# A change to a kernel

A Trainium2 kernel in raw Bass. Each change is traced through the code before it is run; then its result is given, and at the end why.

## The inputs

From the reference program:

~~~python
kernel_name = 'mk_adaln_d1_jaxref_r8_27b5dc'
~~~

The reference program's inputs, by name, type and shape:

~~~text
L0_attn_x: float32 [2, 2048, 256]
L0_attn_Wq: float32 [256, 256]
L0_attn_bq: float32 [256]
L0_attn_Wk: float32 [256, 256]
L0_attn_bk: float32 [256]
L0_attn_Wv: float32 [256, 256]
L0_attn_bv: float32 [256]
L0_attn_Wg: float32 [256, 256]
L0_attn_bg: float32 [256]
L0_attn_Wo: float32 [256, 256]
L0_attn_bo: float32 [256]
L0_ffn_W_up: float32 [1024, 256]
L0_ffn_W_gate: float32 [1024, 256]
L0_ffn_W_down: float32 [256, 1024]
L0_c: float32 [2, 256]
L0_wmod: float32 [256, 1536]
~~~

## The kernel

This version passes the check below. Parts that the changes do not touch are left out, as marked.

~~~python
import numpy as np
import concourse.bass as bass
from concourse import mybir
from contextlib import ExitStack
F32 = mybir.dt.float32
F16 = mybir.dt.float16
ALU = mybir.AluOpType
ACT = mybir.ActivationFunctionType
P = 128
B, T, D = 2, 2048, 256
H = 16
DK = D // H
CS = 64
E = 1024
DC = D // P
EC = E // P
TILES = 2
GT = TILES * P
CH = GT // CS
# ... lines 20 to 25 stand in the diff
LN_EPS = 1e-5
Q_EPS = 1e-8
DEN_EPS = 1e-6
S_N = 2.0 ** 5
S_W = 2.0 ** 10
S_O = 2.0 ** 4
S_H = 2.0 ** -7
S_QKVG = S_N * S_W
# ... lines 34 to 48 left out
    return rope, mask, np.eye(P, dtype=np.float32)
def block_kernel(nc, x, w_attn, w_out, b_attn, b_out, w_up, w_gate, w_down, c_t, w_mod,
                 rope_t, mask_t, ident_t, batch_t, out):
    ctx = ExitStack()
    with ctx:
        def sb(name, shape, dt=F32):
            return ctx.enter_context(nc.sbuf_tensor(name, shape, dt))
        def sem(name):
            return ctx.enter_context(nc.semaphore(name))
# ... lines 58 to 64 left out
        wa32 = sb("wa32", [P, DC, 4 * D])
        wo32 = sb("wo32", [P, DC, D])
        wf32 = sb("wf32", [P, 3, DC * E])
        ba = sb("ba", [1, 4 * D])
        bo_rows = sb("bo_rows", [P, D])
        ones = sb("ones", [1, P])
        mean_mat = sb("mean_mat", [P, P])
        shift = sb("shift", [P, DC, B, 4])
        sa_rows = sb("sa_rows", [P, DC, 2, B, 32])
        ca_scale = sb("ca_scale", [P, DC, B])
        cb_scale = sb("cb_scale", [P, DC, B])
        sb_shift = sb("sb_shift", [P, DC, B])
        gates = sb("gates", [B, 2 * D])
        gate_sign = sb("gate_sign", [B, 2 * D])
        gate_abs = sb("gate_abs", [B, 2 * D])
        gb_scaled = sb("gb_scaled", [P, B, D])
        bo_scaled = sb("bo_scaled", [P, D])
        wa_hi = sb("wa_hi", [P, B, DC, 4 * D], F16)
        wa_lo = sb("wa_lo", [P, B, DC, 4 * D], F16)
        wo_hi = sb("wo_hi", [P, B, DC, D], F16)
        wo_lo = sb("wo_lo", [P, B, DC, D], F16)
        bias_a = sb("bias_a", [P, 4 * D], F16)
        bias_o = sb("bias_o", [P, D], F16)
        pick_a = sb("pick_a", [P, B, P], F16)
        pick_o = sb("pick_o", [P, B, P], F16)
        abs_sums = sb("abs_sums", [P, 3, ABS_CUTS])
        scale3 = sb("scale3", [P, 3])
# ... lines 92 to 98 stand in the diff
        w_down3 = w3[:, 2, :].rearrange("p (e d) -> p e d", e=EC)
        minus_half = sb("minus_half", [P, TILES])
        x_in = sb("x_in", [P, 2, TILES, D])
# ... lines 102 to 107 left out
        n1 = sb("n1", [P, TILES, D])
# ... lines 109 to 123 left out
        o_lo = sb("o_lo", [P, DC, GT], F16)
        x1 = sb("x1", [P, 2, TILES, D])
        n2 = sb("n2", [P, TILES, D])
        h2 = sb("h2", [P, DC, GT])
        h2_hi = sb("h2_hi", [P, DC, GT], F16)
        h2_lo = sb("h2_lo", [P, DC, GT], F16)
        hid = sb("hid", [P, PAIRS, 2, GT])
        hid_hi = sb("hid_hi", [P, 2, EC, GT], F16)
# ... lines 132 to 138 stand in the diff
        ps_gate = [bank[1][:, :].rearrange("p (e t) -> p e t", e=2), bank[3][:, :].rearrange("p (e t) -> p e t", e=2)]
        ps_tr = bank[4][:, :].rearrange("p (c t) -> p c t", c=DC)
        ps_qk = bank[5]
        ps_vg = bank[6]
        ps_kv = bank[7][:, 0:2 * VW].rearrange("p (h v) -> p h v", h=2)
        ps_num = [bank[7][:, 0:2 * VW].rearrange("p (h v) -> p h v", h=2),
                  bank[5][:, 0:2 * VW].rearrange("p (h v) -> p h v", h=2)]
        ps_y = bank[5][:, :].rearrange("p (s d) -> p s d", s=TILES)
        ps_mod = bank[7][:, 0:4 * DC * B].rearrange("p (c b n) -> p c b n", c=DC, b=B)
        ps_gates = [bank[2], bank[3]]
        ps_y2 = bank[6][:, :].rearrange("p (s d) -> p s d", s=TILES)
        s_c, s_ident, s_ba, s_mask, s_batch, s_wmod_a, s_wmod_b, s_wa, s_wo = [
            sem(f"{n}_loaded") for n in ("c", "ident", "b_attn", "mask", "batch_rows", "wmod_a", "wmod_b", "w_attn", "w_out")]
        s_wf = [sem(f"w_ffn{m}_loaded") for m in range(3)]
        x_loaded = [sem(f"x_loaded{i}") for i in range(2)]
        xr_loaded = [sem(f"xr_loaded{i}") for i in range(2)]
        rope_loaded = [sem(f"rope_loaded{i}") for i in range(2)]
        stored = [sem(f"stored{i}") for i in range(2)]
        c_tanh, silu_made = sem("c_tanh"), sem("silu_made")
        mod_cols, gate_rows, shift_made, sa_made = sem("mod_cols"), sem("gate_rows"), sem("shift_made"), sem("sa_made")
        ca_made, second_made, gates_spread = sem("ca_made"), sem("second_made"), sem("gates_spread")
        gates_part, gates_made = sem("gates_part"), sem("gates_made")
        bias_sum, bias_hi, bias_lo = sem("bias_sum"), sem("bias_hi"), sem("bias_lo")
        wa_hi_made, wa_lo_made, wo_scl, wo_hi_made, wo_lo_made = [
            sem(n) for n in ("wa_hi_made", "wa_lo_made", "wo_scl", "wo_hi_made", "wo_lo_made")]
        bo_scl, bo_hi_made, bo_lo_made = sem("bo_scl"), sem("bo_hi_made"), sem("bo_lo_made")
# ... lines 165 to 171 stand in the diff
        ln_var = [sem(f"ln{i}_var_scaled") for i in (1, 2)]
        ln_rstd = [sem(f"ln{i}_rstd") for i in (1, 2)]
        ln_done = [sem(f"ln{i}_normalised") for i in (1, 2)]
        n1_turned, n1_hi_made, n1_lo_made = sem("n1_turned"), sem("n1_hi_made"), sem("n1_lo_made")
        qk_projected, vg_projected = sem("qk_projected"), sem("vg_projected")
        rope_multiplied, rope_added, neg_made, exp_made, qk_made = [
            sem(n) for n in ("rope_multiplied", "rope_added", "neg_made", "exp_made", "qk_made")]
        v_copied, gate_made = sem("v_copied"), sem("gate_made")
        q_turned, q_copied = sem("q_turned"), sem("q_copied")
        kv_summed, kv_masked, state_made = sem("kv_summed"), sem("kv_masked"), sem("state_made")
        num_made, den_made, rden_made, num_gated, o_made = [
            sem(n) for n in ("num_made", "den_made", "rden_made", "num_gated", "o_made")]
        o_turned, o_hi_made, o_lo_made = sem("o_turned"), sem("o_hi_made"), sem("o_lo_made")
        y_made, x1_made = sem("y_made"), sem("x1_made")
        n2_turned, h2_made, h2_hi_made, h2_lo_made = [sem(n) for n in ("n2_turned", "h2_made", "h2_hi_made", "h2_lo_made")]
        up_made, gate_up_made, tanh_made, hid_part, hid_made, hid_hi_made, hid_lo_made = [
            sem(n) for n in ("up_made", "gate_up_made", "tanh_made", "hid_part", "hid_made", "hid_hi_made", "hid_lo_made")]
        y2_made, y2_gated, out_made = sem("y2_made"), sem("y2_gated"), sem("out_made")
# ... lines 190 to 192 left out
        def need(eng, semaphore, value):
            if not isinstance(value, int) or value > 0:
                eng.wait_ge(semaphore, value)
        def on(i, g):
            return not isinstance(i, int) or 0 <= g < GROUPS
        def upto(i, g):
            return 2 * i + g + 1 if not isinstance(i, int) else max(0, min(g + 1, GROUPS))
# ... lines 200 to 208 left out
        def _(sp):
            def load_x(i, g):
                need(sp, ln_done[0], TILES * upto(i, g - 2))
                sp.dma_start(x_in[:, g % 2], x_v[g % 2, i + g // 2]).then_inc(x_loaded[g % 2], 16)
            def load_rope(i, g):
                need(sp, rope_multiplied, TILES * upto(i, g - 2))
# ... lines 215 to 223 stand in the diff
            load_rope(0, 0)
            sp.dma_start(wmod[:, :, 2 * D:6 * D], wmod_v[:, :, 2 * D:6 * D]).then_inc(s_wmod_b, 16)
            load_x(0, 1)
            sp.dma_start(mask[:], mask_t).then_inc(s_mask, 16)
            sp.dma_start(batch_rows[:], batch_t).then_inc(s_batch, 16)
            sp.dma_start(wo32[:], w_out.rearrange("(c p) n -> p c n", p=P)).then_inc(s_wo, 16)
            sp.dma_start(bo_rows[:], b_out.broadcast_to([P, D])).then_inc(s_wo, 16)
            sp.dma_start(wf32[:, 0].rearrange("p (c e) -> p c e", c=DC), w_up.rearrange("(c p) e -> p c e", p=P)).then_inc(s_wf[0], 16)
            sp.dma_start(wf32[:, 1].rearrange("p (c e) -> p c e", c=DC), w_gate.rearrange("(c p) e -> p c e", p=P)).then_inc(s_wf[1], 16)
            sp.dma_start(wf32[:, 2].rearrange("p (e d) -> p e d", e=EC), w_down.rearrange("(e p) d -> p e d", p=P)).then_inc(s_wf[2], 16)
            def step(i, k):
# ... lines 235 to 249 left out
        def _(pool):
            nc.gpsimd.memset(ones[:], 1.0).then_inc(const_made, 1)
            nc.gpsimd.memset(mean_mat[:], 1.0 / (D * E)).then_inc(const_made, 1)
            nc.gpsimd.memset(minus_half[:], -0.5).then_inc(const_made, 1)
            nc.gpsimd.memset(pick_a[:], 0.0).then_inc(picks_zeroed, 1)
            nc.gpsimd.memset(pick_o[:], 0.0).then_inc(picks_zeroed, 1)
            nc.gpsimd.memset(state[:, :, CH - 1], 0.0).then_inc(const_made, 1)
            nc.gpsimd.memset(v_ext[:, :, :, :, P:VW], 1.0).then_inc(const_made, 1)
            pool.wait_ge(picks_zeroed, 2)
# ... lines 259 to 265 stand in the diff
                        n += 1
            pool.wait_ge(picks_made, n)
            def inverse_std(i, g, which):
# ... lines 269 to 274 stand in the diff
                    pool.wait_ge(kv_masked, CH * (upto(i, at) - 1) + c + 1)
                    nc.gpsimd.tensor_tensor(state[:, at % 2, c], state[:, at % 2, CH - 1], kv_m[:, c], ALU.add)\
# ... lines 277 to 280 left out
                def split_hidden(f, p):
                    pool.wait_ge(hid_hi_made, PAIRS * (upto(i, f) - 1) + p + 1)
                    nc.gpsimd.tensor_tensor(hid_lo[:, f % 2, 2 * p:2 * p + 2], hid[:, p],
                                            hid_hi[:, f % 2, 2 * p:2 * p + 2], ALU.subtract).then_inc(hid_lo_made, 1)
                def divide(s):
                    pool.wait_ge(num_gated, TILES * (upto(i, at) - 1) + s + 1)
                    nc.gpsimd.tensor_tensor(o[:, s].rearrange("p (h e) -> p h e", h=H),
                                            gated[:, s].rearrange("p (h e) -> p h e", h=H),
                                            rden[:, s].unsqueeze(2).broadcast_to([P, H, DK]), ALU.mult)\
# ... lines 290 to 297 stand in the diff
                    add_state(1)
                    add_state(2)
# ... lines 300 to 306 stand in the diff
                    need(pool, stored[dn % 2], 16 * (i + dn // 2))
                    nc.gpsimd.tensor_tensor(out_sb[:, dn % 2], y2g[:], x1[:, dn % 2], ALU.add).then_inc(out_made, 1)
# ... lines 309 to 319 left out
        def _(act):
            act.wait_ge(s_c, 16)
            nc.scalar.activation(c_th[:], c_sb[:], ACT.Tanh, scale=0.5).then_inc(c_tanh, 1)
            def sum_abs(m):
                act.wait_ge(s_wf[m], 16)
                width = DC * E // ABS_CUTS
                for q in range(ABS_CUTS):
                    need(act, abs_made, ABS_CUTS * m + q)
                    nc.scalar.activation(abs_junk[:, 0:width], wf32[:, m, width * q:width * (q + 1)], ACT.Abs,
                                         accum_out=abs_sums[:, m, q:q + 1]).then_inc(abs_made, 1)
            def setup(place):
                if place == "norm turned":
                    act.wait_ge(ca_made, 1)
                    act.wait_ge(s_wa, 16)
                    for c in range(DC):
                        nc.scalar.activation(wa_hi[:, 0, c], wa32[:, c], ACT.Copy, scale=ca_scale[:, c, 0:1])\
                          .then_inc(wa_hi_made, 1)
                    for half in range(2):
                        act.wait_ge(bias_sum, half + 1)
                        nc.scalar.activation(bias_a[:, 512 * half:512 * (half + 1)], bank[half][:], ACT.Copy, scale=S_W)\
                          .then_inc(bias_hi, 1)
                    for c in range(DC):
                        nc.scalar.activation(wa_hi[:, 1, c], wa32[:, c], ACT.Copy, scale=ca_scale[:, c, 1:2])\
# ... lines 343 to 357 stand in the diff
                    act.wait_ge(neg_made, TILES * (upto(i, pr) - 1) + s + 1)
                    nc.scalar.activation(neg[:, s], neg[:, s], ACT.Exp).then_inc(exp_made, 1)
                def values_and_gate(s):
                    n = TILES * (upto(i, pr) - 1) + s + 1
                    act.wait_ge(vg_projected, n)
                    nc.scalar.activation(v_ext[:, pr % 2, s, :, 0:P],
                                         ps_vg[:, 0:D].rearrange("p (h v) -> p h v", h=2), ACT.Copy,
                                         scale=S_O / S_QKVG).then_inc(v_copied, 1)
                    nc.scalar.activation(gate_t[:, pr % 2, s], ps_vg[:, D:2 * D], ACT.Tanh,
                                         scale=0.5 / S_QKVG).then_inc(gate_made, 1)
# ... lines 368 to 373 left out
                def hidden_high(f, p):
                    act.wait_ge(hid_made, PAIRS * (upto(i, f) - 1) + p + 1)
                    nc.scalar.activation(hid_hi[:, f % 2, 2 * p:2 * p + 2], hid[:, p], ACT.Copy)\
                      .then_inc(hid_hi_made, 1)
                if on(i, at):
                    act.wait_ge(q_turned, upto(i, at))
# ... lines 380 to 389 stand in the diff
                        nc.scalar.activation(h2[:, c], ps_tr[:, c], ACT.Identity,
                                             scale=cb_scale[:, c, ff % 2:ff % 2 + 1],
                                             bias=sb_shift[:, c, ff % 2:ff % 2 + 1]).then_inc(h2_made, 1)
                    act.wait_ge(h2_made, DC * upto(i, ff))
                    nc.scalar.activation(h2_hi[:], h2[:], ACT.Copy).then_inc(h2_hi_made, 1)
                if on(i, pr):
                    keys_exp(1)
# ... lines 397 to 405 stand in the diff
                if on(i, at):
                    act.wait_ge(o_turned, upto(i, at))
# ... lines 408 to 417 stand in the diff
                if on(i, nxt):
                    act.wait_ge(n1_turned, upto(i, nxt))
# ... lines 420 to 425 stand in the diff
        @block.vector
# ... lines 427 to 442 stand in the diff
                    dve.wait_ge(mod_cols, 1)
                    nc.vector.tensor_scalar(shift[:, :, :, 0:2], ps_mod[:, :, :, 0:2], 0.5, None, ALU.mult).then_inc(shift_made, 1)
                    dve.wait_ge(shift_made, 1)
                    nc.vector.tensor_scalar(ca_scale[:], shift[:, :, :, 1], 1.0, S_W, ALU.add, ALU.mult).then_inc(ca_made, 1)
                    for b in range(B):
                        nc.vector.tensor_copy(sa_rows[:, :, :, b], shift[:, :, b, 0:1].unsqueeze(3)
                                              .broadcast_to([P, DC, 2, 32])).then_inc(sa_made, 1)
# ... lines 450 to 462 stand in the diff
                    dve.wait_ge(gates_part, 1)
                    nc.vector.scalar_tensor_tensor(gate_abs[:], gate_sign[:], 1.0, bank[3][0:B, :], ALU.subtract, ALU.mult)\
                      .then_inc(gates_part, 1)
                    dve.wait_ge(gates_part, 2)
# ... lines 467 to 496 stand in the diff
                    dve.wait_ge(scale_made, 1)
                    nc.vector.tensor_scalar(thr[:, 0], scale3[:], 0.5, None, ALU.mult).then_inc(thr_made, 1)
                    nc.vector.tensor_scalar(thr[:, 1], scale3[:], -0.5, None, ALU.mult).then_inc(thr_made, 1)
# ... lines 500 to 511 stand in the diff
            def mean_var(i, g, which):
                for s in range(TILES):
                    nc.vector.bn_aggr(mv[:, which, s], stats[:, which, s]).then_inc(ln_mv[which], 1)
                dve.wait_ge(ln_mv[which], TILES * upto(i, g))
                nc.vector.tensor_scalar(var_s[:, which], mv[:, which, :, 1], LN_EPS, S_N ** -2, ALU.add, ALU.mult)\
                  .then_inc(ln_var[which], 1)
            def normalise(i, g, which, src, dst):
                dve.wait_ge(ln_rstd[which], upto(i, g))
                for s in range(TILES):
                    nc.vector.tensor_scalar(dst[:, s], src[:, s], mv[:, which, s, 0:1], rstd[:, which, s:s + 1],
                                            ALU.subtract, ALU.mult).then_inc(ln_done[which], 1)
            def step(i, k):
                nxt, pr, at, ff, dn = k + 1, k, k - 1, k - 2, k - 3
                def mask_state(c):
                    dve.wait_ge(kv_summed, CH * (upto(i, at) - 1) + c + 1)
                    nc.vector.tensor_tensor(kv_m[:, c], ps_kv, mask[:], ALU.mult).then_inc(kv_masked, 1)
                def rotate(s):
# ... lines 529 to 535 left out
                    nc.vector.tensor_tensor(neg[:, s].rearrange("p (h f u) -> p h f u", f=DK // 2, u=2), pairs[:, :, :, ::-1],
                                            rope[:, pr % 2, s, DK:2 * DK].rearrange("p (f u) -> p f u", u=2).unsqueeze(1)
                                            .broadcast_to([P, 2 * H, DK // 2, 2]), ALU.mult).then_inc(rope_multiplied, 1)
# ... lines 539 to 556 left out
                def gate_num(s):
# ... lines 558 to 561 left out
                    nc.vector.scalar_tensor_tensor(gated[:, s].rearrange("p (h e) -> p h e", h=2),
                                                   gate_t[:, at % 2, s].rearrange("p (h e) -> p h e", h=2), 1.0,
                                                   ps_num[s][:, :, 0:P], ALU.add, ALU.mult)
                    dve.wait_ge(den_made, n)
                    nc.vector.reciprocal(rden[:, s], den[:, s]).then_inc(num_gated, 1)
                if on(i, dn):
# ... lines 568 to 581 stand in the diff
                    negative(0)
                if on(i, at):
# ... lines 584 to 590 stand in the diff
                if on(i, at):
# ... lines 592 to 600 stand in the diff
                    nc.vector.tensor_tensor(h2_lo[:], h2[:], h2_hi[:], ALU.subtract).then_inc(h2_lo_made, 1)
                if on(i, dn):
                    dve.wait_ge(y2_made, upto(i, dn))
                    need(dve, out_made, upto(i, dn) - 1)
                    nc.vector.tensor_tensor(y2g[:], ps_y2, gb_scaled[:, dn % 2:dn % 2 + 1].broadcast_to([P, TILES, D]),
                                            ALU.mult).then_inc(y2_gated, 1)
                if on(i, at):
# ... lines 608 to 625 stand in the diff
                    dve.wait_ge(o_hi_made, upto(i, at))
                    nc.vector.tensor_tensor(o_lo[:], ps_tr, o_hi[:], ALU.subtract).then_inc(o_lo_made, 1)
                if on(i, ff):
                    silu_gate(ff, 2)
                if on(i, at):
# ... lines 631 to 633 left out
                    nc.vector.scalar_tensor_tensor(x1[:, at % 2], ps_y, 1.0 / S_Y, x_res[:, at % 2], ALU.mult, ALU.add)\
                      .then_inc(x1_made, 1)
                    dve.wait_ge(x1_made, upto(i, at))
                    tile_stats(i, at, 1, x1[:, at % 2])
                    dve.wait_ge(ln_stats[1], TILES * upto(i, at))
                if on(i, nxt):
                    dve.wait_ge(n1_hi_made, upto(i, nxt))
# ... lines 641 to 649 stand in the diff
            steps(dve, step)
        @block.tensor
        def _(pe):
            def mod_columns(kinds):
                for c in range(DC):
                    for n, which in kinds:
                        for kk in range(DC):
                            col = which * D + c * P
                            last = nc.tensor.matmul(ps_mod[:, c, :, n], wmod[:, kk, col:col + P], silu_c[:, kk],
# ... lines 659 to 668 stand in the diff
                    pe.wait_ge(const_made, 5)
                    for half in range(2):
                        cols = slice(512 * half, 512 * (half + 1))
                        for c in range(DC):
                            nc.tensor.matmul(bank[half][:], sa_rows[:, c].rearrange("p a b n -> p (a b n)"),
                                             wa32[:, c, cols], start=c == 0, stop=False)
                        nc.tensor.matmul(bank[half][:], ones[:], ba[:, cols], start=False, stop=True).then_inc(bias_sum, 1)
                    pe.wait_ge(picks_made, 4 * B)
                if place == "first projected":
                    pe.wait_ge(s_wmod_b, 16)
                    for kk in range(DC):
                        rhs = wmod[:, kk].rearrange("p (n d) -> p n d", n=6)[:, 2::3, :]
# ... lines 681 to 686 stand in the diff
                    pe.wait_ge(gates_made, 1)
# ... lines 688 to 694 stand in the diff
                    pe.wait_ge(wo_lo_made, B)
# ... lines 696 to 705 stand in the diff
                        last = nc.tensor.transpose(ps_tr[:, c, s * P:(s + 1) * P], src[:, s, c * P:(c + 1) * P], ident[:])
                return last
            def step(i, k):
                nxt, pr, at, ff, dn = k + 1, k, k - 1, k - 2, k - 3
                def project(s, cols, dst, b, sig, first):
                    toks = slice(s * P, (s + 1) * P)
                    if first:
                        pe.wait_ge(wa_lo_made, DC * (b + 1))
# ... lines 714 to 719 left out
                    nc.tensor.matmul(dst[:], pick_a[:, b], bias_a[:, cols], start=False, stop=True).then_inc(sig, 1)
                def project_qk(s):
                    if s == 0:
                        need(pe, x1_made, upto(i, pr - 2))
                        pe.wait_ge(n1_lo_made, upto(i, pr))
                    else:
                        pe.wait_ge(rope_multiplied, TILES * (upto(i, pr) - 1) + 1)
# ... lines 727 to 733 stand in the diff
                def sum_kv(c):
# ... lines 735 to 740 stand in the diff
                    for h in range(2):
# ... lines 742 to 770 left out
                def down(s):
                    if s == 0:
                        pe.wait_ge(hid_lo_made, PAIRS * upto(i, dn) - 1)
                        need(pe, gate_made, TILES * upto(i, pr - 1))
                    toks = slice(s * P, (s + 1) * P)
                    for e in range(EC):
                        if s == 0 and e == EC - 2:
                            pe.wait_ge(hid_lo_made, PAIRS * upto(i, dn))
                        nc.tensor.matmul(ps_y2[:, s], hid_hi[:, dn % 2, e, toks], w_down3[:, e], start=e == 0, stop=False)
                        last = nc.tensor.matmul(ps_y2[:, s], hid_lo[:, dn % 2, e, toks], w_down3[:, e],
# ... lines 781 to 783 left out
                if on(i, at):
                    pe.wait_ge(qk_made, TILES * upto(i, at))
# ... lines 786 to 791 stand in the diff
                    setup("first projected")
                if k == 3:
                    setup("before down")
                if on(i, at):
# ... lines 796 to 813 stand in the diff
                if k == 2:
# ... lines 815 to 831 stand in the diff
                if k == 1:
                    setup("before output")
                if on(i, at):
                    pe.wait_ge(o_lo_made, upto(i, at))
                    pe.wait_ge(num_gated, TILES * upto(i, at))
                    for s in range(TILES):
                        toks = slice(s * P, (s + 1) * P)
                        for c in range(DC):
                            nc.tensor.matmul(ps_y[:, s], o_hi[:, c, toks], wo_hi[:, at % 2, c], start=c == 0, stop=False)
                            nc.tensor.matmul(ps_y[:, s], o_hi[:, c, toks], wo_lo[:, at % 2, c], start=False, stop=False)
# ... lines 842 to 855 stand in the diff
def kernel(**inputs):
# ... lines 857 to 883 left out
~~~

## The check

Each version is built for the chip and then run in the instruction-level simulator with its race detector on. The run must end, and the outputs must be finite and agree with the reference within bounds. A version can fail by a data race, a semaphore race, a deadlock, NaN or inf, wrong values, a read of memory that it has not written, or a refusal by the build. The simulator fills memory that was never written with NaN and refuses most reads of bytes that still belong to an earlier tile.

## Change 1, to the kernel above

~~~diff
--- before.py
+++ after.py
@@ -20,6 +20,7 @@
 GROUPS = B * T // GT
 FIRST = 5
 ABS_CUTS = 2
+WARM_UP = 12
 PAIRS = EC // 2
 HH = P // DK
 VW = P + HH
@@ -92,7 +93,7 @@
         thr = sb("thr", [P, 2, 3])
         tanh_scale = sb("tanh_scale", [P, 1])
         prod3 = sb("prod3", [P, 2])
-        below = sb("below", [P, DC * E], F16)
+        ga_rows = sb("ga_rows", [P, B, D])
         w3 = sb("w3", [P, 3, DC * E], F16)
         w_up3 = w3[:, 0, :].rearrange("p (c e) -> p c e", c=DC)
         w_gate3 = w3[:, 1, :].rearrange("p (c e) -> p c e", c=DC)
@@ -132,7 +133,8 @@
         hid_lo = sb("hid_lo", [P, 2, EC, GT], F16)
         y2g = sb("y2g", [P, TILES, D])
         out_sb = sb("out_sb", [P, 2, TILES, D])
-        wo_scaled = x1[:, 0]
+        wo_scaled = [x1[:, b] for b in range(B)]
+        below = [hid_hi[:, 1].rearrange("p e t -> p (e t)"), hid_lo[:, 1].rearrange("p e t -> p (e t)")]
         abs_junk = hid[:, 0:2].rearrange("p a b c -> p (a b c)")
         bank = [ctx.enter_context(nc.psum_tensor(f"bank{i}", [P, 512], F32)) for i in range(8)]
         ps_up = [bank[0][:, :].rearrange("p (e t) -> p e t", e=2), bank[2][:, :].rearrange("p (e t) -> p e t", e=2)]
@@ -165,7 +167,7 @@
         abs_made, abs_added, scale_sum, scale_made, thr_made = [
             sem(n) for n in ("abs_made", "abs_added", "scale_sum", "scale_made", "thr_made")]
         below_made, ternary_made, gb_made = sem("below_made"), sem("ternary_made"), sem("gb_made")
-        const_made = sem("const_made")
+        const_made, ga_spread = sem("const_made"), sem("ga_spread")
         picks_zeroed, picks_made = sem("picks_zeroed"), sem("picks_made")
         ln_stats = [sem(f"ln{i}_stats") for i in (1, 2)]
         ln_mv = [sem(f"ln{i}_mean_var") for i in (1, 2)]
@@ -215,9 +217,9 @@
                 sp.dma_start(rope[:, g % 2], rope_t[i + g // 2].rearrange("p (s c) -> p s c", s=TILES))\
                   .then_inc(rope_loaded[g % 2], 16)
             sp.dma_start(c_sb[:], c_t.rearrange("(k p) b -> p k b", p=P)).then_inc(s_c, 16)
-            load_x(0, 0)
             wmod_v = w_mod.rearrange("(k p) n -> p k n", p=P)
             sp.dma_start(wmod[:, :, 0:2 * D], wmod_v[:, :, 0:2 * D]).then_inc(s_wmod_a, 16)
+            load_x(0, 0)
             sp.dma_start(ident[:], ident_t).then_inc(s_ident, 16)
             sp.dma_start(wa32[:], w_attn.rearrange("(c p) n -> p c n", p=P)).then_inc(s_wa, 16)
             sp.dma_start(ba[:], b_attn).then_inc(s_ba, 16)
@@ -259,7 +261,7 @@
             pool.wait_ge(const_made, 5)
             n = 0
             for b in range(B):
-                for pick, value, rows in ((pick_a, S_N, (32 * b, 64 + 32 * b)), (pick_o, S_O, (64 * b, 64 * b + 32))):
+                for pick, value, rows in ((pick_a, S_N, (32 * b, 64 + 32 * b)), (pick_o, 2 * S_O, (64 * b, 64 * b + 32))):
                     for row in rows:
                         need(pool, picks_made, n)
                         nc.gpsimd.memset(pick[row:row + 1, b, :], value).then_inc(picks_made, 1)
@@ -269,6 +271,21 @@
                 pool.wait_ge(ln_var[which], upto(i, g))
                 nc.gpsimd.tensor_tensor(rstd[:, which], var_s[:, which], minus_half[:], ALU.pow)\
                   .then_inc(ln_rstd[which], 1)
+            def less(m):
+                pool.wait_ge(thr_made, 4)
+                need(pool, ternary_made, m - 1)
+                nc.gpsimd.tensor_scalar(below[m % 2], wf32[:, m], thr[:, 1, m:m + 1], None, ALU.is_lt).then_inc(below_made, 1)
+            def setup(place):
+                if place == "output weights":
+                    pool.wait_ge(s_wo, 32)
+                    for b in range(B):
+                        pool.wait_ge(ga_spread, b + 1)
+                        nc.gpsimd.tensor_tensor(wo_scaled[b], wo32[:], ga_rows[:, b:b + 1].broadcast_to([P, DC, D]), ALU.mult)\
+                          .then_inc(wo_scl, 1)
+                if place == "output split":
+                    for b in range(B):
+                        pool.wait_ge(wo_hi_made, b + 1)
+                        nc.gpsimd.tensor_tensor(wo_lo[:, b], wo_scaled[b], wo_hi[:, b], ALU.subtract).then_inc(wo_lo_made, 1)
             def step(i, k):
                 nxt, pr, at, ff, dn = k + 1, k, k - 1, k - 2, k - 3
                 def add_state(c):
@@ -290,8 +307,12 @@
                       .then_inc(o_made, 1)
                 if on(i, at):
                     add_state(0)
+                if k == 1:
+                    setup("output weights")
                 if on(i, dn):
                     split_hidden(dn, PAIRS - 1)
+                if k == 0:
+                    inverse_std(i, nxt, 0)
                 if on(i, pr):
                     add_rope(0)
                 if on(i, at):
@@ -300,7 +321,13 @@
                     add_state(3)
                 if on(i, pr):
                     add_rope(1)
-                if on(i, nxt):
+                if k == 1:
+                    setup("output split")
+                    less(0)
+                    less(1)
+                if k == 2:
+                    less(2)
+                if on(i, nxt) and k != 0:
                     inverse_std(i, nxt, 0)
                 if on(i, dn):
                     pool.wait_ge(y2_gated, upto(i, dn))
@@ -343,15 +370,23 @@
                           .then_inc(wa_hi_made, 1)
                 if place == "first exp":
                     sum_abs(0)
-                if place == "first values":
+                if place == "sums":
+                    sum_abs(1)
+                    sum_abs(2)
+                if place == "output weights":
+                    for b in range(B):
+                        act.wait_ge(gates_spread, b + 1)
+                        nc.scalar.activation(ga_rows[:, b], ps_gates[b][:, 0:D], ACT.Copy, scale=0.25 * S_W).then_inc(ga_spread, 1)
+                if place == "output split":
                     for b in range(B):
                         act.wait_ge(wo_scl, b + 1)
-                        nc.scalar.activation(wo_hi[:, b], wo_scaled, ACT.Copy).then_inc(wo_hi_made, 1)
+                        nc.scalar.activation(wo_hi[:, b], wo_scaled[b], ACT.Copy).then_inc(wo_hi_made, 1)
                     act.wait_ge(bo_scl, 2)
                     nc.scalar.activation(bias_o[:], bo_scaled[:], ACT.Copy).then_inc(bo_hi_made, 1)
-                if place == "second values":
-                    sum_abs(1)
-                    sum_abs(2)
+                if place == "down gates":
+                    act.wait_ge(thr_made, 5)
+                    for b in range(B):
+                        nc.scalar.activation(gb_scaled[:, b], ps_gates[b][:, D:2 * D], ACT.Copy, scale=prod3[:, 1:2]).then_inc(gb_made, 1)
             def step(i, k):
                 nxt, pr, at, ff, dn = k + 1, k, k - 1, k - 2, k - 3
                 def keys_exp(s):
@@ -380,10 +415,16 @@
                     nc.scalar.activation(q_t[:], ps_tr, ACT.Copy).then_inc(q_copied, 1)
                 if on(i, dn):
                     hidden_high(dn, PAIRS - 1)
+                if k == 1:
+                    setup("output weights")
                 if on(i, pr):
                     keys_exp(0)
+                    if k < 3:
+                        values_and_gate(0)
                 if k == 0:
                     setup("first exp")
+                if k == 1:
+                    setup("down gates")
                 if on(i, ff):
                     act.wait_ge(n2_turned, upto(i, ff))
                     for c in range(DC):
@@ -397,9 +438,12 @@
                 if on(i, ff):
                     tanh_up(0)
                 if on(i, pr):
-                    values_and_gate(0)
-                if k == 0:
-                    setup("first values")
+                    if k < 3:
+                        values_and_gate(1)
+                    else:
+                        values_and_gate(0)
+                if k == 1:
+                    setup("output split")
                 if on(i, ff):
                     hidden_high(ff, 0)
                     tanh_up(1)
@@ -408,10 +452,8 @@
                     nc.scalar.activation(o_hi[:], ps_tr, ACT.Copy).then_inc(o_hi_made, 1)
                 if on(i, ff):
                     hidden_high(ff, 1)
-                if on(i, pr):
+                if on(i, pr) and k >= 3:
                     values_and_gate(1)
-                if k == 0:
-                    setup("second values")
                 if on(i, ff):
                     tanh_up(2)
                     hidden_high(ff, 2)
@@ -420,6 +462,8 @@
                     nc.scalar.activation(n1_hi[:], ps_tr, ACT.Copy).then_inc(n1_hi_made, 1)
                 if k == -1:
                     setup("norm turned")
+                if k == 0:
+                    setup("sums")
                 if on(i, ff):
                     tanh_up(3)
             steps(act, step)
@@ -427,16 +471,13 @@
         def _(dve):
             dve.wait_ge(c_tanh, 1)
             nc.vector.scalar_tensor_tensor(silu_c[:], c_th[:], 1.0, c_sb[:], ALU.add, ALU.mult).then_inc(silu_made, 1)
-            def weights_low(b):
-                for c in range(DC):
-                    dve.wait_ge(wa_hi_made, DC * b + c + 1)
-                    nc.vector.scalar_tensor_tensor(wa_lo[:, b, c], wa32[:, c], ca_scale[:, c, b:b + 1], wa_hi[:, b, c],
-                                                   ALU.mult, ALU.subtract).then_inc(wa_lo_made, 1)
+            def weights_low(b, c):
+                dve.wait_ge(wa_hi_made, DC * b + c + 1)
+                nc.vector.scalar_tensor_tensor(wa_lo[:, b, c], wa32[:, c], ca_scale[:, c, b:b + 1], wa_hi[:, b, c],
+                                               ALU.mult, ALU.subtract).then_inc(wa_lo_made, 1)
             def ternary(m):
-                need(dve, ternary_made, m)
-                nc.vector.tensor_scalar(below[:], wf32[:, m], thr[:, 1, m:m + 1], None, ALU.is_lt).then_inc(below_made, 1)
                 dve.wait_ge(below_made, m + 1)
-                nc.vector.scalar_tensor_tensor(w3[:, m], wf32[:, m], thr[:, 0, m:m + 1], below[:],
+                nc.vector.scalar_tensor_tensor(w3[:, m], wf32[:, m], thr[:, 0, m:m + 1], below[m % 2],
                                                ALU.is_gt, ALU.subtract).then_inc(ternary_made, 1)
             def setup(place):
                 if place == "normalised":
@@ -450,13 +491,14 @@
                 if place == "norm split":
                     dve.wait_ge(ca_made, 1)
                     dve.wait_ge(s_wa, 16)
-                    weights_low(0)
+                    for c in range(DC):
+                        weights_low(0, c)
+                if place == "bias":
                     for half in range(2):
                         cols = slice(512 * half, 512 * (half + 1))
                         dve.wait_ge(bias_hi, half + 1)
                         nc.vector.scalar_tensor_tensor(bias_a[64:P, cols], bank[half][64:P, :], S_W, bias_a[64:P, cols],
                                                        ALU.mult, ALU.subtract).then_inc(bias_lo, 1)
-                    weights_low(1)
                 if place == "first rotated":
                     dve.wait_ge(gate_rows, 1)
                     nc.vector.tensor_scalar(gate_sign[:], bank[3][0:B, :], 0.0, 2.0, ALU.is_ge, ALU.mult).then_inc(gates_part, 1)
@@ -467,30 +509,25 @@
                     nc.vector.tensor_scalar(gate_sign[:], gate_sign[:], 1.0, None, ALU.subtract).then_inc(gates_part, 1)
                     dve.wait_ge(gates_part, 3)
                     nc.vector.scalar_tensor_tensor(gates[:], gate_abs[:], 0.5, gate_sign[:], ALU.max, ALU.mult).then_inc(gates_made, 1)
+                if place == "second columns":
                     dve.wait_ge(mod_cols, 2)
                     nc.vector.tensor_scalar(cb_scale[:], ps_mod[:, :, :, 3], 0.5, 1.0, ALU.mult, ALU.add).then_inc(second_made, 1)
                     nc.vector.tensor_scalar(sb_shift[:], ps_mod[:, :, :, 2], 0.5 * S_N, None, ALU.mult).then_inc(second_made, 1)
-                if place == "second normalised":
-                    dve.wait_ge(gates_spread, B)
+                if place == "output bias":
+                    dve.wait_ge(ga_spread, B)
                     dve.wait_ge(s_wo, 32)
                     for b in range(B):
-                        need(dve, wo_lo_made, b)
-                        nc.vector.scalar_tensor_tensor(wo_scaled, wo32[:], 0.25 * S_W,
-                                                       ps_gates[b][:, 0:D].unsqueeze(1).broadcast_to([P, DC, D]),
-                                                       ALU.mult, ALU.mult).then_inc(wo_scl, 1)
                         r = slice(64 * b, 64 * b + 64)
-                        nc.vector.scalar_tensor_tensor(bo_scaled[r], bo_rows[r], 0.5 * S_W, ps_gates[b][r, 0:D],
-                                                       ALU.mult, ALU.mult).then_inc(bo_scl, 1)
-                        dve.wait_ge(wo_hi_made, b + 1)
-                        nc.vector.tensor_tensor(wo_lo[:, b], wo_scaled, wo_hi[:, b], ALU.subtract).then_inc(wo_lo_made, 1)
-                if place == "step 0":
-                    dve.wait_ge(s_mask, 16)
+                        nc.vector.tensor_tensor(bo_scaled[r], bo_rows[r], ga_rows[r, b], ALU.mult).then_inc(bo_scl, 1)
+                if place == "output bias low":
                     dve.wait_ge(bo_hi_made, 1)
                     for b in range(B):
                         r = slice(64 * b + 32, 64 * b + 64)
                         nc.vector.tensor_tensor(bias_o[r], bo_scaled[r], bias_o[r], ALU.subtract).then_inc(bo_lo_made, 1)
+                if place == "sums":
                     dve.wait_ge(abs_made, 3 * ABS_CUTS)
                     nc.vector.tensor_reduce(scale3[:], abs_sums[:], axis=mybir.AxisListType.X, op=ALU.add).then_inc(abs_added, 1)
+                    dve.wait_ge(s_mask, 16)
                 if place == "scales":
                     dve.wait_ge(scale_sum, 1)
                     nc.vector.tensor_scalar(scale3[:], bank[0][:, 0:3], Q_EPS, None, ALU.add).then_inc(scale_made, 1)
@@ -500,12 +537,8 @@
                     nc.vector.tensor_scalar(tanh_scale[:], scale3[:, 0:1], 0.5 / S_N, None, ALU.mult).then_inc(thr_made, 1)
                     nc.vector.tensor_tensor(prod3[:, 0:1], scale3[:, 0:1], scale3[:, 1:2], ALU.mult).then_inc(thr_made, 1)
                     dve.wait_ge(thr_made, 4)
-                    nc.vector.tensor_tensor(prod3[:, 1:2], prod3[:, 0:1], scale3[:, 2:3], ALU.mult).then_inc(thr_made, 1)
-                    dve.wait_ge(thr_made, 5)
-                    for b in range(B):
-                        nc.vector.tensor_scalar(gb_scaled[:, b], ps_gates[b][:, D:2 * D], prod3[:, 1:2], 0.25 / S_H,
-                                                ALU.mult, ALU.mult).then_inc(gb_made, 1)
-                    ternary(0)
+                    nc.vector.scalar_tensor_tensor(prod3[:, 1:2], prod3[:, 0:1], 0.25 / S_H, scale3[:, 2:3],
+                                                   ALU.mult, ALU.mult).then_inc(thr_made, 1)
             def tile_stats(i, g, which, src):
                 for s in range(TILES):
                     nc.vector.bn_stats(stats[:, which, s], src[:, s]).then_inc(ln_stats[which], 1)
@@ -568,14 +601,14 @@
                     silu_gate(dn, PAIRS - 1)
                 if on(i, at):
                     mask_state(0)
+                if k == 1:
+                    setup("sums")
                 if on(i, ff):
                     normalise(i, ff, 1, x1[:, ff % 2], n2)
                 if on(i, pr):
                     rotate(0)
                 if k == 0:
-                    setup("first rotated")
-                if k == 1:
-                    setup("scales")
+                    weights_low(1, 0)
                 if on(i, at):
                     mask_state(1)
                 if on(i, pr):
@@ -584,7 +617,7 @@
                     mask_state(2)
                 if on(i, pr):
                     elu_one(0)
-                if on(i, nxt):
+                if on(i, nxt) and k != 0:
                     dve.wait_ge(x_loaded[nxt % 2], 16 * (i + nxt // 2 + 1))
                     tile_stats(i, nxt, 0, x_in[:, nxt % 2])
                     dve.wait_ge(ln_stats[0], TILES * upto(i, nxt))
@@ -592,9 +625,12 @@
                     mask_state(3)
                 if on(i, pr):
                     rotate(1)
-                if k == 1:
-                    ternary(1)
-                if on(i, nxt):
+                if k == 0:
+                    weights_low(1, 1)
+                if k == 1:
+                    setup("scales")
+                    setup("output bias")
+                if on(i, nxt) and k != 0:
                     mean_var(i, nxt, 0)
                 if on(i, ff):
                     dve.wait_ge(h2_hi_made, upto(i, ff))
@@ -608,18 +644,21 @@
                     gate_num(0)
                 if on(i, pr):
                     negative(1)
+                if k == 0:
+                    setup("second columns")
                 if on(i, at):
                     gate_num(1)
-                if on(i, nxt):
-                    normalise(i, nxt, 0, x_in[:, nxt % 2], n1)
                 if k == -1:
                     setup("normalised")
-                if k == 0:
-                    setup("second normalised")
+                if on(i, nxt) and k != 0:
+                    normalise(i, nxt, 0, x_in[:, nxt % 2], n1)
                 if on(i, ff):
                     silu_gate(ff, 0)
                 if on(i, pr):
                     elu_one(1)
+                if k == 1:
+                    setup("output bias low")
+                    ternary(0)
                 if on(i, ff):
                     silu_gate(ff, 1)
                 if on(i, at):
@@ -641,9 +680,17 @@
                     nc.vector.tensor_tensor(n1_lo[:], ps_tr, n1_hi[:], ALU.subtract).then_inc(n1_lo_made, 1)
                 if k == -1:
                     setup("norm split")
+                    dve.wait_ge(x_loaded[1], 16)
+                    tile_stats(i, 1, 0, x_in[:, 1])
+                    dve.wait_ge(ln_stats[0], 2 * TILES)
+                    mean_var(i, 1, 0)
+                    setup("bias")
+                    normalise(i, 1, 0, x_in[:, 1], n1)
                 if k == 0:
-                    setup("step 0")
-                if k == 1:
+                    setup("first rotated")
+                if k == 1:
+                    ternary(1)
+                if k == 2:
                     ternary(2)
                 if on(i, at):
                     mean_var(i, at, 1)
@@ -659,10 +706,11 @@
                                                     start=kk == 0, stop=kk == DC - 1)
                 last.then_inc(mod_cols, 1)
             def setup(place):
-                if place == "norm turned":
+                if place == "norm made":
                     pe.wait_ge(s_wmod_a, 16)
                     pe.wait_ge(silu_made, 1)
                     mod_columns(((0, 0), (1, 1)))
+                if place == "norm turned":
                     pe.wait_ge(sa_made, B)
                     pe.wait_ge(s_wa, 16)
                     pe.wait_ge(s_ba, 16)
@@ -681,6 +729,7 @@
                         last = nc.tensor.matmul(bank[3][0:B, :].rearrange("p (n d) -> p n d", n=2), silu_c[:, kk], rhs,
                                                 start=kk == 0, stop=kk == DC - 1)
                     last.then_inc(gate_rows, 1)
+                if place == "first values":
                     pe.wait_ge(shift_made, 1)
                     mod_columns(((2, 3), (3, 4)))
                 if place == "gates":
@@ -688,7 +737,7 @@
                     pe.wait_ge(s_batch, 16)
                     for b in range(B):
                         nc.tensor.matmul(ps_gates[b][:], batch_rows[:, b], gates[:], start=True, stop=True).then_inc(gates_spread, 1)
-                if place == "step 0":
+                if place == "mean":
                     pe.wait_ge(abs_added, 1)
                     nc.tensor.matmul(bank[0][:, 0:3], mean_mat[:], scale3[:], start=True, stop=True).then_inc(scale_sum, 1)
                 if place == "before output":
@@ -696,10 +745,12 @@
                     pe.wait_ge(bo_lo_made, 2)
                 if place == "before up":
                     pe.wait_ge(ternary_made, 2)
+                    pe.wait_ge(gb_made, B)
                 if place == "before down":
                     pe.wait_ge(ternary_made, 3)
-                    pe.wait_ge(gb_made, B)
-            pe.wait_ge(s_ident, 16)
+            pe.wait_ge(const_made, 2)
+            for _ in range(WARM_UP):
+                nc.tensor.matmul(bank[6][:, 0:P], mean_mat[:], mean_mat[:], start=True, stop=True)
             def turn(src):
                 for s in range(TILES):
                     for c in range(DC):
@@ -727,7 +778,10 @@
                     project(s, slice(0, 2 * D), ps_qk, pr % 2, qk_projected, s == 0 and k in (0, 1))
                 def project_vg(s):
                     if s == 0:
-                        need(pe, y2_gated, upto(i, dn))
+                        if k < 3:
+                            need(pe, gate_made, TILES * upto(i, pr - 1))
+                        else:
+                            need(pe, y2_gated, upto(i, dn))
                     else:
                         pe.wait_ge(gate_made, TILES * (upto(i, pr) - 1) + 1)
                     project(s, slice(2 * D, 4 * D), ps_vg, pr % 2, vg_projected, False)
@@ -735,6 +789,8 @@
                     s, r = c // 2, slice(CS * (c % 2), CS * (c % 2 + 1))
                     if c == 0:
                         need(pe, num_gated, TILES * (upto(i, at) - 1) - 1)
+                        if k == 1:
+                            pe.wait_ge(second_made, 2)
                         pe.wait_ge(v_copied, TILES * upto(i, at))
                     else:
                         pe.wait_ge(kv_masked, CH * (upto(i, at) - 1) + c)
@@ -786,6 +842,8 @@
                     need(pe, n1_lo_made, upto(i, pr))
                     turn(qk[:, at % 2]).then_inc(q_turned, 1)
                     sum_kv(0)
+                if k == 1:
+                    setup("gates")
                 if on(i, pr):
                     project_qk(0)
                 if k == 0:
@@ -796,18 +854,26 @@
                     sum_kv(1)
                 if on(i, dn):
                     down(0)
+                elif k in (0, 1, 2):
+                    project_vg(0)
+                if k == 0:
+                    setup("first values")
                 if on(i, at):
                     sum_kv(2)
                 if on(i, pr):
                     project_qk(1)
                 if on(i, at):
                     sum_kv(3)
+                if k == 1:
+                    setup("mean")
                 if on(i, ff):
                     pe.wait_ge(ln_done[1], TILES * upto(i, ff))
                     need(pe, q_copied, upto(i, at))
                     turn(n2).then_inc(n2_turned, 1)
                 if on(i, dn):
                     down(1)
+                elif k in (0, 1, 2):
+                    project_vg(1)
                 if on(i, at):
                     numerator(0)
                     numerator(1)
@@ -815,17 +881,15 @@
                     setup("before up")
                 if on(i, ff):
                     up_gate(0)
-                if on(i, pr):
+                if on(i, pr) and k >= 3:
                     project_vg(0)
-                if k == 0:
-                    setup("gates")
                 if on(i, ff):
                     up_gate(1)
                 if on(i, at):
                     pe.wait_ge(o_made, TILES * upto(i, at))
                     need(pe, h2_made, DC * upto(i, ff))
                     turn(o).then_inc(o_turned, 1)
-                if on(i, pr):
+                if on(i, pr) and k >= 3:
                     project_vg(1)
                 if on(i, ff):
                     up_gate(2)
@@ -842,14 +906,15 @@
                             nc.tensor.matmul(ps_y[:, s], o_lo[:, c, toks], wo_hi[:, at % 2, c], start=False, stop=False)
                         last = nc.tensor.matmul(ps_y[:, s], pick_o[:, at % 2], bias_o[:], start=False, stop=True)
                     last.then_inc(y_made, 1)
+                if k == -1:
+                    setup("norm made")
+                    pe.wait_ge(s_ident, 16)
                 if on(i, nxt):
                     pe.wait_ge(ln_done[0], TILES * upto(i, nxt))
                     need(pe, o_lo_made, upto(i, at))
                     turn(n1).then_inc(n1_turned, 1)
                 if k == -1:
                     setup("norm turned")
-                if k == 0:
-                    setup("step 0")
                 if on(i, ff):
                     up_gate(3)
             steps(pe, step)
~~~

### Trace

1. Hunks in order.
 - `WARM_UP = 12` is added.
 - `below` (4096 B per partition) goes and `ga_rows` (2048 B) comes.
 - `wo_scaled` becomes both slots of `x1`. `below` becomes slot 1 of `hid_hi` and `hid_lo`.
 - `ga_spread` is added, and `load_x(0, 0)` moves behind `wmod`.
 - `pick_o` holds `2 * S_O`.
 - Pool gains `less(m)`, the `wo_scaled` products, the `wo_lo` subtractions and an early `inverse_std` at k=0.
 - ACT gains `ga_rows` and `gb_scaled`. Its value/gate copies and `sum_abs` move.
 - DVE: the weight, bias, gate, mask, sum and scale setups move, and group 1's LN moves into k=-1.
 - PE: warm-up matmuls go to bank 6. `project_vg`, "gates" (banks 2 and 3), "mean" (bank 0) and the second mod columns (bank 7) move, a wait on `second_made` is added, and the waits on `gb_made` and `s_ident` change place.

2. Warm-up. `pe.wait_ge(const_made, 2)` is met by the first two Pool memsets, `ones` and `mean_mat`. Each Q7 core runs them in order, so the third cannot finish before the second. Bank 6 next belongs to `project_vg(0)` on the same PE, and matmuls complete in order. `s_ident` is awaited at k=-1 before the first `turn`.

3. Aliases. `x1[:, b]` is [128,2,256], the shape of `wo32`. Group 0's `x1` write at k=1 follows `y_made`, and PE passed `wo_lo_made >= 2` in "before output" first. The last Pool read of both slots is therefore over. `below[0]` is 8*256 = 2048 fp16, equal to DC*E. `less(2)` reuses it after `ternary_made >= 1`. Slot 1 of `hid_hi` is next written for f=1 at k=3, after `hid_made` from a DVE that finished `ternary(2)` at the end of k=2. Both aliases hold.

4. Early LN for group 1. DVE at k=-1 waits `x_loaded[1] >= 16`, `ln_stats >= 4`, `ln_mv >= 4`, then `ln_rstd >= 2`. Pool at k=0 reaches `inverse_std(0, 1, 0)` with nothing earlier in that step, since `at` and `dn` are off. `n1` is overwritten after `n1_hi_made >= 1`, which follows the first turn. PE turns group 1 at k=0 on `ln_done >= 4`. The counts match, and k=0 no longer repeats them.

5. Bank 7. "first values" adds mod columns 2 and 3 after `shift_made >= 1`. DVE reads them on `mod_cols >= 2`. `sum_kv(0)` at k=1 now waits `second_made >= 2` before overwriting the bank.

6. Banks 2 and 3. "gates" at k=1 waits for the gate rows. ACT alone reads the spread gates, in `ga_rows` and `gb_scaled`. "before up" waits `gb_made >= 2` before `up_gate` writes, so the moved wait is early enough.

7. Do waits form a cycle at k=1? DVE "sums" needs `abs_made >= 6`, which ACT issued at k=0. "mean" on PE follows `sum_kv(3)`, which needs three masks. DVE "scales" follows `mask_state(3)` and `rotate(1)`. ACT "down gates" needs `thr_made >= 5`. Before it, ACT has already issued `keys_exp(0)` and `values_and_gate(0)`, which are what DVE's `elu_one(0)` and PE's `project_vg(1)` need. Pool "output split" needs `wo_hi_made`; ACT gives it after `values_and_gate(1)`, and `vg_projected` for that comes from PE without Pool's later work. Pool's `less` needs `thr_made >= 4`, which DVE issues before the `normalise` that waits for Pool. No cycle shows in the printed lines.

8. Values. The bias now carries 0.25*S_W in place of 0.5*S_W, and `pick_o` doubles it. `prod3[:, 1]` takes in 0.25/S_H. `wo_scaled` keeps 0.25*S_W. The products agree.

9. New operands. Pool touches only SBUF in `less`, the weight products and the subtractions. PSUM is read by ACT and DVE. `ga_rows` takes less space than the old `below`.

10. Removed block "step 0" on DVE carried `s_mask >= 16`, `bo_hi_made >= 1` and `abs_made >= 6`, at the end of k=0. The last two reappear before their readers. Where is `s_mask` now? It is the last line of DVE "sums": `dve.wait_ge(s_mask, 16)`.

11. The reader of `mask` is `nc.vector.tensor_tensor(kv_m[:, c], ps_kv, mask[:], ALU.mult)`. At k=1, `at` = 0, so `on(0, 0)` holds and DVE issues `mask_state(0)`. Only then comes `if k == 1: setup("sums")`. The first read of `mask` thus precedes the wait for its load, while c=1, 2, 3 are covered.

12. Does another line order the load before that read? `mask_state(0)` waits `kv_summed >= 1`. That comes from PE `sum_kv(0)`, which depends on `v_copied`, `qk_made` and `second_made`. None of these waits on `s_mask`, and no printed line of PE, ACT or Pool does.

13. Could a later DMA on SP stand in? ACT waited `s_wf[0] >= 16` in "first exp" at k=0 before `v_copied` reached 2, and that DMA is issued after the mask's. The Trainium skill's DMA page says completion is not FIFO per issuing engine: another DMA's full semaphore does not show that an earlier one landed. Only the full `s_mask` count orders the 128-partition mask write, and DVE has not taken it. In time the load will probably have landed, so the data may be correct, but the two accesses stay unordered.

14. Left-out lines (`rotate`, the SP step, the rest of `project`) could hold further waits. None is counted on.

15. Weighing: the aliases, bank handovers and counts close. The one open access is DVE's first read of `mask` at k=1 against the SP DMA that writes it, present on every schedule. The forecast is a data race report on `mask`. The remaining doubt is whether the detector takes DMAs of one queue as ordered.

Verdict before the run: it fails with a data race (chance of passing: 23 in 100).

### Result

The version passed the check.

## Why change 1 passed

A near version failed with a data race:

~~~text
RaceCondition: Serialization hazard (Pool instruction with Q7 core 4 reading SBUF partitions 64-79 then Pool instruction with Q7 core 0 reading SBUF partitions 64-79): the earlier instruction is Pool instruction #27 and engine Pool is only synchronized with Pool instructions through #26 when the current instruction issues; two Q7 cores both reading, or both writing, the same 16 SBUF partitions at the same time can corrupt data and hang the Pool engine (seen on trn2 hardware). Make the Pool engine wait for the earlier instruction's completion before it issues the current one.
Earlier instruction:
[cut]
~~~

From that version to this one (the hunks that bear on the fault; 5 others are left out):

~~~diff
--- before.py
+++ after.py
@@ -280,16 +280,11 @@
                     pool.wait_ge(s_wo, 32)
                     for b in range(B):
-                        r = slice(64 * b, 64 * b + 64)
                         pool.wait_ge(ga_spread, b + 1)
-                        nc.gpsimd.tensor_tensor(bo_scaled[r], bo_rows[r], ga_rows[r, b], ALU.mult).then_inc(bo_scl, 1)
-                        need(pool, wo_lo_made, b)
-                        nc.gpsimd.tensor_tensor(wo_scaled, wo32[:], ga_rows[:, b:b + 1].broadcast_to([P, DC, D]), ALU.mult)\
+                        nc.gpsimd.tensor_tensor(wo_scaled[b], wo32[:], ga_rows[:, b:b + 1].broadcast_to([P, DC, D]), ALU.mult)\
                           .then_inc(wo_scl, 1)
+                if place == "output split":
+                    for b in range(B):
                         pool.wait_ge(wo_hi_made, b + 1)
-                        nc.gpsimd.tensor_tensor(wo_lo[:, b], wo_scaled, wo_hi[:, b], ALU.subtract).then_inc(wo_lo_made, 1)
-                    pool.wait_ge(bo_hi_made, 1)
-                    for b in range(B):
-                        r = slice(64 * b + 32, 64 * b + 64)
-                        nc.gpsimd.tensor_tensor(bias_o[r], bo_scaled[r], bias_o[r], ALU.subtract).then_inc(bo_lo_made, 1)
+                        nc.gpsimd.tensor_tensor(wo_lo[:, b], wo_scaled[b], wo_hi[:, b], ALU.subtract).then_inc(wo_lo_made, 1)
             def step(i, k):
                 nxt, pr, at, ff, dn = k + 1, k, k - 1, k - 2, k - 3
@@ -515,4 +514,15 @@
                     nc.vector.tensor_scalar(cb_scale[:], ps_mod[:, :, :, 3], 0.5, 1.0, ALU.mult, ALU.add).then_inc(second_made, 1)
                     nc.vector.tensor_scalar(sb_shift[:], ps_mod[:, :, :, 2], 0.5 * S_N, None, ALU.mult).then_inc(second_made, 1)
+                if place == "output bias":
+                    dve.wait_ge(ga_spread, B)
+                    dve.wait_ge(s_wo, 32)
+                    for b in range(B):
+                        r = slice(64 * b, 64 * b + 64)
+                        nc.vector.tensor_tensor(bo_scaled[r], bo_rows[r], ga_rows[r, b], ALU.mult).then_inc(bo_scl, 1)
+                if place == "output bias low":
+                    dve.wait_ge(bo_hi_made, 1)
+                    for b in range(B):
+                        r = slice(64 * b + 32, 64 * b + 64)
+                        nc.vector.tensor_tensor(bias_o[r], bo_scaled[r], bias_o[r], ALU.subtract).then_inc(bo_lo_made, 1)
                 if place == "sums":
                     dve.wait_ge(abs_made, 3 * ABS_CUTS)
@@ -620,4 +630,5 @@
                 if k == 1:
                     setup("scales")
+                    setup("output bias")
                 if on(i, nxt) and k != 0:
                     mean_var(i, nxt, 0)
@@ -647,4 +658,5 @@
                     elu_one(1)
                 if k == 1:
+                    setup("output bias low")
                     ternary(0)
                 if on(i, ff):
~~~

The easiest place to break is arithmetic on half the partitions, beside Pool's full-width work. In the near version Pool issued `wo_lo[:, b]` on all partitions. It then issued `bo_scaled[r]` with `r = slice(64 * b, 64 * b + 64)`, waiting only on `ga_spread`; `need(pool, wo_lo_made, b)` came after it. For b=1 the operand starts at partition 64, so core 0 reads 64-79, which core 4 reads in a full-width operation. The likely pair is `wo_lo` for b=0, then `bo_scaled` for b=1. The rule comes from the message: two Q7 cores must not both read the same 16 partitions unless Pool is synchronized with the earlier instruction when the later one issues.

Here that line is `nc.vector.tensor_tensor(bo_scaled[r], bo_rows[r], ga_rows[r, b], ALU.mult)`, and the `bias_o[r]` subtraction is on DVE too. Pool's added arithmetic all starts at partition 0. Its remaining printed sliced writes, the `pick` memsets, are chained by `need(pool, picks_made, n)` and closed by `pool.wait_ge(picks_made, n)`. On DVE the inputs of each sliced operation start in the same quadrant, and `ga_spread`, `s_wo` and `bo_hi_made` order the data.

On a chip. No chip run of this version is shown, and a pass in the simulator leaves that open.

The trace in hindsight. Step 13 went wrong. It said "Only the full `s_mask` count orders the 128-partition mask write", taking the page's non-FIFO warning as general. The page's example is a later k=1 DMA against an earlier k=16 one. Here the later `wf32[:, 0]` load has 128 partitions as slowest dimension on both sides, so k=16. Each engine's semaphore write lands only after that engine's earlier writes, the mask's included. `act.wait_ge(s_wf[m], 16)` in `sum_abs(0)` precedes `values_and_gate(1)` at k=0, then `v_copied`, `sum_kv(0)` and `kv_summed` lead to `mask_state(0)`. Step 12 ended too early for the same reason. That the race detector credits this chain is likely; no message shows it.

Step 9 checked only Pool's memories and no start partitions. It never asked why `bo_scaled[r]` sits on DVE, which is the near version's risk.

To carry over. When work moves to or from Pool, list each operand's start partition and, where the starts of two Pool instructions differ, look for a wait or an explicit drain that shows the earlier one complete before the later one issues. When a DMA wait is dropped, work out the engine count of a later awaited DMA on that queue before calling the earlier load unordered.
